# A change to a kernel

A Trainium2 kernel in Tile for eight cores. Each change is traced through the code before it is run; then its result is given, and at the end why.

## The inputs

From the reference program:

~~~python
kernel_name = 'mk_prb_d1_jaxref_r4_6cadab'
~~~

The reference program's inputs, by name, type and shape, before any split over the cores:

~~~text
L0_attn_x: bfloat16 [4, 1024, 512]
L0_attn_Wq_down: bfloat16 [512, 192]
L0_attn_q_norm_w: bfloat16 [192]
L0_attn_Wq_up: bfloat16 [192, 2048]
L0_attn_Wq_pe: bfloat16 [192, 1024]
L0_attn_Wkv_down: bfloat16 [512, 128]
L0_attn_kv_norm_w: bfloat16 [128]
L0_attn_Wkv_up: bfloat16 [128, 2048]
L0_attn_Wk_pe: bfloat16 [512, 64]
L0_attn_k_pe_norm_w: bfloat16 [64]
L0_attn_Wo: bfloat16 [2048, 512]
L0_ffn_weight: bfloat16 [512, 512]
L0_ffn_rram_variation: bfloat16 [512, 512]
~~~

## The kernel

This version passes the check below.

~~~python
import ml_dtypes
import numpy as np
import concourse.bass as bass
from concourse import mybir
from concourse.libnrt import PhysicalAddress, get_dma_mask_from_physical, logical_to_physical_core_id
F32 = mybir.dt.float32
BF16 = mybir.dt.bfloat16
AF = mybir.ActivationFunctionType
ALU = mybir.AluOpType
POOL, SP = mybir.EngineType.Pool, mybir.EngineType.SP
T = 1024
D = 512
H = 16
SCALE = (128 + 64) ** (-0.5)
def input_shard_spec():
    all8 = ("core_a", "core_b", "hbm")
    return {
        "L0_attn_x": (("core_a", "core_b"), None, None),
        "L0_attn_Wq_up": (None, all8),
        "L0_attn_Wo": (all8, None),
        "L0_ffn_weight": (all8, None),
        "L0_ffn_rram_variation": (all8, None),
    }
def _tables():
    inv = (1.0 / np.float32(10000.0) ** (np.arange(0, 64, 2, dtype=np.float32) / np.float32(64))).astype(np.float32)
    pos = np.arange(T, dtype=np.float32)
    fr = np.outer(pos, inv).astype(np.float32)
    emb = np.concatenate([fr, fr], axis=-1)
    cos, sin = np.cos(emb).astype(np.float32), np.sin(emb).astype(np.float32)
    sgn = np.concatenate([-np.ones(32), np.ones(32)]).astype(np.float32)
    nat = np.zeros((2, 128, 2, 4, 64), np.float32)
    csq = np.zeros((2, 128, 512), np.float32)
    mask = np.zeros((2, 128, 2, 64), np.float32)
    for h in range(2):
        p = np.array([256 * j + 128 * b + 64 * h + r for j in range(4) for b in range(2) for r in range(64)])
        csq[h, :64] = cos[p].T
        csq[h, 64:] = sin[p].T
        nat[h, :, 0] = cos[p].reshape(4, 128, 64).transpose(1, 0, 2)
        nat[h, :, 1] = (sin * sgn)[p].reshape(4, 128, 64).transpose(1, 0, 2)
        tri = (np.arange(64)[:, None] <= np.arange(64)[None, :]).astype(np.float32)
        for b in range(2):
            mask[h, 64 * b:64 * b + 64, b] = tri
            mask[h, 64 * (1 - b):64 * (1 - b) + 64, b] = float(h)
    mq = np.full((2, 128, 2, 128), -1e30, np.float32)
    for h in range(2):
        for b in range(2):
            for t in range(b + 1):
                mq[h, 64 * b:64 * b + 64, t] = 0.0 if t < b else (mask[h, :, b].T - 1.0) * 1e30
    bf = ml_dtypes.bfloat16
    packed_mask = np.ascontiguousarray(mask.reshape(2, 128, 128).astype(bf)).view(np.float32)
    own = np.concatenate([nat.reshape(2, 128, 512), csq, packed_mask], axis=2)
    return own, np.eye(128).astype(bf), mq.reshape(2, 128, 256)
def route(arm, rank):
    lg = arm.logical - arm.logical % 8 + rank
    phys = logical_to_physical_core_id(lg, arm.node_id_4, trn_type="TRN2")
    pa = PhysicalAddress.from_phys(phys)
    return pa, get_dma_mask_from_physical(int(arm) % 128, phys)
def engines(mask, first, n):
    es = [e for e in range(16) if mask >> e & 1]
    return sum(1 << e for e in es[first:first + n])
def kernel(tc, ins, outs):
    from contextlib import ExitStack
    nc = tc.nc
    out = outs[0]
    own_np, id_np, mq_np = _tables()
    own_d = nc.inline_tensor(own_np, name="own_tables")
    id_d = nc.inline_tensor(id_np, name="ident")
    mq_d = nc.inline_tensor(mq_np, name="cmask_q")
    nc.scalar.preload_act_table_set("natural_log_exp_and_others")
    with ExitStack() as es:
        cp = es.enter_context(tc.sbuf_pool(name="const", bufs=1))
        ep = es.enter_context(tc.sbuf_pool(name="early", bufs=1))
        ap_ = es.enter_context(tc.sbuf_pool(name="attn", bufs=1))
        psS = es.enter_context(tc.psum_pool(name="psS", bufs=2))
        psG = es.enter_context(tc.psum_pool(name="psG", bufs=4))
        recv = cp.tile([128, 4, 256], BF16, name="recv")
        wqaG = cp.tile([128, 8, 512], BF16, name="wqaG")
        woG = cp.tile([128, 8, 1280], BF16, name="woG")
        every = [cp.tile([128, 8, 512], BF16, name=f"every{j}") for j in range(4)]
        redo = [nc.dram_tensor(f"redo{j}", [128, 8, 512], BF16) for j in range(4)]
        flags = cp.tile([2, 8, 16], F32, name="flags")
        cc = es.enter_context(tc.collective(
            replica_groups=[list(range(8))],
            shared_outs=[recv[:], wqaG[:], woG[:], flags[:]] + [e[:] for e in every + redo], sems=9))
        body(nc, tc, cc, ins, out, cp, ep, ap_, psS, psG, recv, wqaG, woG, every, redo, flags, own_d, id_d, mq_d)
def body(nc, tc, cc, ins, out, cp, ep, ap_, psS, psG, recv, wqaG, woG, every, redo, flags, own_d, id_d, mq_d):
        s_kv, s_wqa, s_wo, s_flag, s_redo, *s_out = cc.sems
        x = ins["L0_attn_x"]
        pid = nc.sync.partition_id()
        half = pid % 2
        xown = cp.tile([128, 4, 512], BF16, name="xown")
        wd = ep.tile([128, 4, 384], BF16, name="wd")
        wkv = ep.tile([128, 2, 128], BF16, name="wkv")
        wqup = ep.tile([128, 2, 256], BF16, name="wqup")
        wo = ep.tile([128, 2, 512], BF16, name="wo")
        fw = ep.tile([64, 512], BF16, name="fw")
        fr = ep.tile([64, 512], BF16, name="fr")
        wper = ep.tile([128, 2, 16, 64], BF16, name="wper", tag="wper")
        wpe = cp.tile([128, 2, 16, 2, 64], BF16, name="wpe")
        ident = cp.tile([128, 128], BF16, name="ident")
        own = cp.tile([128, 1088], F32, name="own")
        nat = own[:, 0:512].rearrange("p (a i d) -> p a i d", a=2, d=64)
        csq = own[:, 512:1024]
        maskt = own[:, 1024:1088].bitcast(BF16).rearrange("p (a d) -> p a d", a=2)
        qnw = cp.tile([128, 2], BF16, name="qnw")
        kvw = cp.tile([128, 1], BF16, name="kvw")
        kpw = cp.tile([128, 64], BF16, name="kpw")
        qnwf = cp.tile([128, 2], F32, name="qnwf")
        kvwf = cp.tile([128, 1], F32, name="kvwf")
        eps = cp.tile([128, 2], F32, name="eps")
        nc.gpsimd.memset(eps[:, 0:1], 1e-5)
        nc.gpsimd.memset(eps[:, 1:2], 1e-6)
        nc.vector.memset(wqup[96:128, :, :], 0.0)
        nc.vector.memset(wpe[96:128, :, :, :, :], 0.0)
        nc.gpsimd.memset(qnw[:], 0.0)
        xo = x[0].rearrange("(j b h r) d -> b h r j d", b=2, h=2, r=64)
        def ld(e, o, i):
            return e.dma_start(o, i)
        ld(nc.scalar, ident[:], id_d[:, :])
        ld(nc.scalar, wqup[0:96], ins["L0_attn_Wq_up"].rearrange("(c p) n -> p c n", p=96))
        ld(nc.scalar, wd[:, :, 128:192], ins["L0_attn_Wk_pe"].rearrange("(k p) n -> p k n", p=128))
        ld(nc.scalar, wd[:, :, 0:128], ins["L0_attn_Wkv_down"].rearrange("(k p) n -> p k n", p=128))
        for b2 in range(2):
            ld(nc.sync, xown[64 * b2:64 * b2 + 64, :, :], xo[b2, bass.ds(half, 1)].squeeze(0))
        ld(nc.sync, wkv[:], ins["L0_attn_Wkv_up"].rearrange("c (a r d) -> r c a d", a=2, r=8)[bass.ds(pid, 1)].squeeze(0))
        ld(nc.sync, wd[:, :, 192:384], ins["L0_attn_Wq_down"].rearrange("(k p) n -> p k n", p=128))
        ld(nc.gpsimd, qnw[0:96], ins["L0_attn_q_norm_w"].rearrange("(c p) -> p c", p=96))
        ld(nc.gpsimd, kvw[:], ins["L0_attn_kv_norm_w"][:].unsqueeze(1))
        ld(nc.gpsimd, kpw[:], ins["L0_attn_k_pe_norm_w"][:].unsqueeze(0).to_broadcast([128, 64]))
        ld(nc.sync, own[:], own_d[bass.ds(half, 1)].squeeze(0))
        ld(nc.sync, wper[0:96], ins["L0_attn_Wq_pe"].rearrange("(c p) (h d) -> p c h d", p=96, d=64))
        ld(nc.sync, wo[:], ins["L0_attn_Wo"].rearrange("(h p) n -> p h n", p=128))
        ld(nc.sync, fw[:], ins["L0_ffn_weight"][:, :])
        ld(nc.sync, fr[:], ins["L0_ffn_rram_variation"][:, :])
        def act_copy(o, i, scale=None):
            if scale is None:
                nc.scalar.copy(o, i)
            else:
                nc.scalar.activation(o, i, AF.Copy, scale=scale)
        def dve_copy(o, i, scale=None):
            if scale is None:
                nc.vector.tensor_copy(o, i)
            else:
                nc.vector.tensor_scalar(o, i, scale, None, ALU.mult)
        cnt = [0]
        def ev(o, i, scale=None):
            cnt[0] += 1
            (act_copy if cnt[0] % 2 else dve_copy)(o, i, scale)
        wkT = ep.tile([128, 2, 128], BF16, name="wkT")
        wqT = ep.tile([128, 4, 128], BF16, name="wqT")
        pt = psG.tile([128, 4, 128], BF16, name="pt", tag="g")
        for i in range(2):
            nc.tensor.transpose(pt[:, i, :], wkv[:, i, :], ident[:])
        act_copy(wkT[:], pt[:, 0:2, :])
        pt = psG.tile([128, 4, 128], BF16, name="pt", tag="g")
        for c in range(2):
            for i in range(2):
                nc.tensor.transpose(pt[:, 2 * c + i, :], wqup[:, c, 128 * i:128 * i + 128], ident[:])
        dve_copy(wqT[:], pt[:])
        pw = psG.tile([128, 512], F32, name="pw", tag="g")
        for i in range(4):
            nc.tensor.matmul(pw[:, 128 * i:128 * i + 128], wqT[:, i, :], wkT[:, 0, :], start=(i == 0), stop=(i == 3))
        wqaS = ep.tile([128, 512], BF16, name="wqaS")
        act_copy(wqaS[:], pw[:])
        cc.remote_dma_broadcast_einops(wqaG[:], wqaS[:], remote_sem=s_wqa, repeat="R p f -> S p R f")
        cc.wait_inc(s_wqa, 16, acquire=[wqaG[:]])
        ckvT = cp.tile([128, 4, 2, 128], BF16, name="ckvT")
        kpeT = cp.tile([128, 4, 2, 128], BF16, name="kpeT")
        cqT = cp.tile([128, 2, 512], BF16, name="cqT")
        ckv1 = cp.tile([128, 4, 2, 130], BF16, name="ckv1")
        kn = ep.tile([128, 4, 64], F32, name="kn")
        stg = ep.tile([128, 4, 256], BF16, name="stg")
        nc.gpsimd.memset(ckv1[:, :, :, 128:130], 1.0)
        mv = ep.tile([128, 4, 2], F32, name="mv")
        lt = ep.tile([128, 4], F32, name="lt")
        rst = ep.tile([128, 4], F32, name="rst")
        ss = ep.tile([128, 4, 3], F32, name="ss")
        lt2 = ep.tile([128, 4, 3], F32, name="lt2")
        rs2 = ep.tile([128, 4, 3], F32, name="rs2")
        cqn = ep.tile([128, 4, 2, 128], BF16, name="cqn")
        nc.gpsimd.memset(cqn[:, :, :, 96:128], 0.0)
        t1 = ep.tile([128, 4, 64], F32, name="t1")
        t2 = ep.tile([128, 4, 64], F32, name="t2")
        kr = stg[:, :, 128:256]
        nc.vector.tensor_copy(qnwf[:], qnw[:])
        nc.vector.tensor_copy(kvwf[:], kvw[:])
        def rms(pd, j, s):
            a, b = ((0, 128), (128, 192), (192, 384))[s]
            sq = ep.tile([128, 192], BF16, name="sqj", tag="sqj", bufs=2)
            nc.scalar.activation(sq[:, 0:b - a], pd[:, a:b], AF.Square, scale=float((b - a) ** -0.5), accum_out=ss[:, j, s:s + 1])
        pds = []
        for q in range(2):
            js = slice(2 * q, 2 * q + 2)
            for j in (2 * q, 2 * q + 1):
                st = ep.tile([128, 6], F32, name="st", tag="st", bufs=4)
                nc.vector.bn_stats(st[:], xown[:, j, :])
                nc.vector.bn_aggr(mv[:, j, :], st[:])
            nc.scalar.activation(lt[:, js], mv[:, js, 1], AF.Ln, bias=eps[:, 0:1])
            nc.scalar.activation(rst[:, js], lt[:, js], AF.Exp, scale=-0.5)
        for q in range(2):
            js = slice(2 * q, 2 * q + 2)
            for j in (2 * q, 2 * q + 1):
                xn = ep.tile([128, 512], BF16, name="xn", tag="xn", bufs=4)
                nc.vector.tensor_scalar(xn[:], xown[:, j, :], mv[:, j, 0:1], rst[:, j:j + 1], ALU.subtract, ALU.mult)
                pt = psS.tile([128, 4, 128], BF16, name="pt", tag="ps")
                for k in range(4):
                    nc.tensor.transpose(pt[:, k, :], xn[:, 128 * k:128 * k + 128], ident[:])
                xT = ep.tile([128, 4, 128], BF16, name="xT", tag="xT", bufs=4)
                ev(xT[:], pt[:])
                pd = psG.tile([128, 512], F32, name="pd", tag="g")
                for k in range(4):
                    nc.tensor.matmul(pd[:, 0:384], xT[:, k, :], wd[:, k, :], start=(k == 0), stop=(k == 3))
                for s in (2, 0, 1):
                    rms(pd, j, s)
                pds.append(pd)
        for q in range(2):
            js = slice(2 * q, 2 * q + 2)
            nc.scalar.activation(lt2[:, js], ss[:, js], AF.Ln, bias=eps[:, 1:2])
            nc.scalar.activation(rs2[:, js], lt2[:, js], AF.Exp, scale=-0.5)
            for j in (2 * q, 2 * q + 1):
                nc.vector.tensor_scalar(cqn[:, j, :, 0:96], pds[j][:, 192:384].rearrange("p (c d) -> p c d", c=2), rs2[:, j, 2:3], None, ALU.mult)
            pt = psS.tile([128, 2, 2, 128], BF16, name="pt", tag="ps")
            for c in range(2):
                for t in range(2):
                    nc.tensor.transpose(pt[:, c, t, :], cqn[:, 2 * q + t, c, :], ident[:])
            for c in range(2):
                (act_copy if c else dve_copy)(cqT[:, c, 256 * q:256 * q + 256], pt[:, c].rearrange("p a b -> p (a b)"), qnwf[:, c:c + 1])
            for j in (2 * q, 2 * q + 1):
                act_copy(stg[:, j, 0:128], pds[j][:, 0:128], rs2[:, j, 0:1])
                nc.vector.scalar_tensor_tensor(kn[:, j, :], pds[j][:, 128:192], rs2[:, j, 1:2], kpw[:], ALU.mult, ALU.mult)
        nc.vector.tensor_tensor(t1[:], kn[:], nat[:, 0], ALU.mult)
        nc.gpsimd.tensor_tensor(t2[:, :, 0:32], kn[:, :, 32:64], nat[:, 1, :, 0:32], ALU.mult)
        nc.gpsimd.tensor_tensor(t2[:, :, 32:64], kn[:, :, 0:32], nat[:, 1, :, 32:64], ALU.mult)
        nc.vector.tensor_tensor(kr[:, :, 0:64], t1[:], t2[:], ALU.add)
        nc.vector.tensor_copy(kr[:, :, 64:96], kr[:, :, 32:64])
        nc.vector.tensor_scalar(kr[:, :, 96:128], kr[:, :, 0:32], -1.0, None, ALU.mult)
        for arm in tc.SwitchCoreId([POOL], n=256):
            pa, msk = route(arm, arm.logical % 8 ^ 1)
            cc.remote_dma_fused([
                bass.RemoteDMATransfer(
                    dma_engine_mask=engines(msk, 8 * b2, 8),
                    srcs=[stg[64 * b2:64 * b2 + 64]],
                    dsts=[bass.Dst(recv[64 * (1 - b2):64 * (1 - b2) + 64], rid=pa.rid, pnc=pa.pnc, write_sem=s_kv.sem)],
                    alu_op=bass.HOSTGEN_ALU_COPY)
                for b2 in range(2)])
        cc.wait_inc(s_kv, 16, acquire=[recv[:]])
        for dd in range(2):
            (nc.gpsimd if dd else nc.vector).tensor_copy(wpe[0:96, :, :, dd, :], wper[0:96])
        def key_side(src, b0):
            for b2 in range(2):
                p = 64 * (b2 ^ b0)
                nc.vector.tensor_copy(ckv1[p:p + 64, :, b2, 0:128], src[p:p + 64, :, 0:128])
            for dst, lo, sc in ((ckvT, 0, kvwf[:, 0:1]), (kpeT, 128, None)):
                pt = psS.tile([128, 4, 2, 64], BF16, name="pt", tag="ps")
                for j in range(4):
                    nc.tensor.transpose(pt[:, j].rearrange("p a b -> p (a b)"), src[:, j, lo:lo + 128], ident[:])
                for b2 in range(2):
                    p = 64 * (b2 ^ b0)
                    ev(dst[:, :, b2, p:p + 64], pt[:, :, b2 ^ b0, :], sc)
        qa = cp.tile([128, 16, 512], BF16, name="qa")
        qp = cp.tile([128, 16, 512], BF16, name="qp")
        def qproj(h, pool=psG, tag="g"):
            pa_ = pool.tile([128, 512], F32, name="pqa", tag=tag)
            pp = pool.tile([128, 512], F32, name="pqp", tag=tag)
            for c in range(2):
                nc.tensor.matmul(pa_[:], wqaG[:, h // 2, 256 * c + 128 * (h % 2):256 * c + 128 * (h % 2) + 128], cqT[:, c, :],
                                 start=(c == 0), stop=(c == 1))
            for c in range(2):
                nc.tensor.matmul(pp[:], wpe[:, c, h].rearrange("p a b -> p (a b)"), cqT[:, c, :], start=(c == 0), stop=(c == 1))
            nc.scalar.copy(qa[:, h, :], pa_[:])
            return nc.vector.tensor_tensor(qp[:, h, :], pp[:], csq, ALU.mult).ins
        qproj(0)
        qproj(1)
        key_side(stg, 0)
        for h in range(2, 6):
            qproj(h)
        woS = ep.tile([128, 1280], BF16, name="woS")
        wr = ep.tile([128, 512], BF16, name="wr")
        nc.gpsimd.memset(wr[64:128, :], 0.0)
        pw = psS.tile([128, 1024], F32, name="ps", tag="ps")
        for e in range(2):
            nc.tensor.matmul(pw[:, 512 * e:512 * e + 512], wkT[:, 1, :], wo[:, e, :], start=True, stop=True)
        ev(woS[:, 0:1024], pw[:], kvwf[:, 0:1])
        fa = ep.tile([64, 512], F32, name="fa")
        fb = ep.tile([64, 512], F32, name="fb")
        nc.vector.tensor_scalar(fa[:], fw[:], 0.2, 0.6, ALU.is_gt, ALU.mult)
        nc.vector.tensor_scalar(fb[:], fw[:], -0.2, -0.6, ALU.is_lt, ALU.mult)
        nc.gpsimd.tensor_tensor(fa[:], fa[:], fb[:], ALU.add)
        nc.gpsimd.tensor_tensor(wr[0:64, :], fa[:], fr[:], ALU.add)
        pt = psG.tile([128, 4, 128], BF16, name="pt", tag="g")
        for c in range(4):
            nc.tensor.transpose(pt[:, c, :], wr[:, 128 * c:128 * c + 128], ident[:])
        ev(woS[:, 1024:1280].rearrange("p (a b) -> p a b", b=64), pt[:, :, 0:64])
        cc.remote_dma_broadcast_einops(woG[:], woS[:], remote_sem=s_wo, repeat="R p f -> S p R f")
        cc.wait_inc(s_wo, 16, acquire=[woG[:]])
        key_side(recv, 1)
        for h in range(6, 10):
            qproj(h)
        xqT = cp.tile([128, 4, 512], BF16, name="xqT")
        thr = ep.tile([128, 2, 4], F32, name="thr")
        std = ep.tile([128, 4], F32, name="std")
        def ffn_x():
            nc.scalar.activation(std[:], lt[:], AF.Exp, scale=0.5)
            nc.vector.scalar_tensor_tensor(thr[:, 0], std[:], 0.33, mv[:, :, 0], ALU.mult, ALU.add)
            nc.vector.scalar_tensor_tensor(thr[:, 1], std[:], -0.33, mv[:, :, 0], ALU.mult, ALU.add)
        def ffn_tr(j):
            lo = ep.tile([128, 512], BF16, name="xlo", tag="xlo", bufs=2)
            xq = ep.tile([128, 512], BF16, name="xq", tag="xq", bufs=2)
            nc.vector.tensor_scalar(lo[:], xown[:, j, :], thr[:, 1, j:j + 1], None, ALU.is_lt)
            nc.vector.scalar_tensor_tensor(xq[:], xown[:, j, :], thr[:, 0, j:j + 1], lo[:], ALU.is_gt, ALU.subtract)
            pt = psG.tile([128, 4, 128], BF16, name="pt", tag="g")
            for c in range(4):
                nc.tensor.transpose(pt[:, c, :], xq[:, 128 * c:128 * c + 128], ident[:])
            ev(xqT[:, :, 128 * j:128 * j + 128], pt[:], 0.5)
        NDG = 3
        pdg = [cp.tile([128, 2, 4, 128], BF16, name=f"pdg{i}") for i in range(NDG)]
        for t in pdg:
            nc.gpsimd.memset(t[:, 1, :, 0:64], 0.0)
        dgc = [0]
        r_all = cp.tile([128, 4, 16], F32, name="r_all")
        ones = cp.tile([128, 128], BF16, name="ones")
        nc.gpsimd.memset(ones[:], 1.0)
        def scores(j, g, c):
            ps = psS.tile([128, 1024], F32, name="ps", tag="ps")
            qs = qa[:, 4 * g:4 * g + 4, 128 * j:128 * j + 128]
            qs2 = qp[:, 4 * g:4 * g + 4, 128 * j:128 * j + 128]
            last = c == j
            for s in range(2):
                if last and s == 1:
                    o = ps[:, 512:768]
                    a, b = qs[:, :, 64:128], qs2[:, :, 64:128]
                else:
                    o = ps[:, 512 * s:512 * s + 512]
                    a, b = qs, qs2
                nc.tensor.matmul(o, ckvT[:, c, s, :], a, start=True, stop=False)
                nc.tensor.matmul(o, kpeT[:, c, s, :], b, start=False, stop=True)
            if not last:
                P = ap_.tile([128, 2, 4, 128], BF16, name="P", tag="P", bufs=4)
                nc.scalar.activation(P[:].rearrange("p a b c -> p (a b c)"), ps[:], AF.Exp, scale=SCALE)
            else:
                P = pdg[dgc[0] % NDG]
                dgc[0] += 1
                nc.scalar.activation(P[:, 0].rearrange("p b c -> p (b c)"), ps[:, 0:512], AF.Exp, scale=SCALE)
                nc.scalar.activation(P[:, 1, :, 64:128], ps[:, 512:768].rearrange("p (b c) -> p b c", c=64), AF.Exp, scale=SCALE)
                for s in range(2):
                    m = maskt[:, s].unsqueeze(1).to_broadcast([128, 4, 64])
                    nc.vector.tensor_tensor(P[:, s, :, 64 * s:64 * s + 64], P[:, s, :, 64 * s:64 * s + 64], m, ALU.mult)
            return P
        def pv(j, g, c, P, po):
            for s in range(2):
                kt = 2 * c + s
                for hh in range(4):
                    nc.tensor.matmul(po[hh // 2][:, (hh % 2) * 129:(hh % 2) * 129 + 129], P[:, s, hh, :], ckv1[:, c, s, 0:129],
                                     start=(kt == 0 and hh % 2 == 0), stop=(kt == 2 * j + 1 and hh % 2 == 1))
        def norm(j, g, po):
            on = ap_.tile([128, 4, 128], BF16, name="on", tag="on", bufs=3)
            for e in range(2):
                pv4 = po[e][:, 0:258].rearrange("p (b c) -> p b c", c=129)
                r = r_all[:, j, 4 * g + 2 * e:4 * g + 2 * e + 2]
                nc.vector.reciprocal(r, pv4[:, :, 128])
                nc.vector.tensor_tensor(on[:, 2 * e:2 * e + 2, :], pv4[:, :, 0:128], r.unsqueeze(2).to_broadcast([128, 2, 128]), ALU.mult)
            return on
        def otrans(on):
            pt = psG.tile([128, 4, 128], BF16, name="pt", tag="g")
            for hh in range(4):
                nc.tensor.transpose(pt[:, hh, :], on[:, hh, :], ident[:])
            oT = ap_.tile([128, 4, 128], BF16, name="oT", tag="oT", bufs=4)
            ev(oT[:], pt[:])
            return oT
        def oproj(j, g, oT, pm):
            for hh in range(4):
                nc.tensor.matmul(pm[:], oT[:, hh, :], woG[:, (4 * g + hh) // 2, 512 * (hh % 2):512 * (hh % 2) + 512], start=(g == 0 and hh == 0), stop=False)
        def residual(j, pm):
            for k in range(4):
                nc.tensor.matmul(pm[:], xqT[:, k, 128 * j:128 * j + 128], woG[:, :, 1024 + 64 * k:1088 + 64 * k], start=False, stop=(k == 3))
            res = ap_.tile([128, 512], BF16, name="res", tag="res", bufs=2)
            nc.vector.tensor_tensor(res[:], pm[:], xown[:, j, :], ALU.add)
            return res
        def finish(j, pm):
            res = residual(j, pm)
            ev_t = every[j]
            for arm in tc.SwitchCoreId([POOL, SP], n=256):
                rank = arm.logical % 8
                pa, msk = route(arm, 0)
                cc.remote_dma(ev_t[:, rank, :], res[:], remote_sem=s_out[j], pid=pa.pnc, routing_id=pa.rid,
                              dma_engine_mask=engines(msk, 0, 8))
                if rank == 0:
                    cc.wait_inc(s_out[j], 64, acquire=[ev_t[:]])
                    store(j, ev_t)
        def store(j, src):
            orr = out.rearrange("b (j b2 h r) d -> j b2 h r b d", b2=2, h=2, r=64)
            e4 = src[:].rearrange("p (b h) d -> p b h d", h=2)
            for b2 in range(2):
                for h in range(2):
                    eng = nc.sync if h else nc.gpsimd
                    eng.dma_start(orr[j, b2, h], e4[64 * b2:64 * b2 + 64, :, h, :])
        R_LO, R_HI = 1e-20, 1e20
        def guard_flag():
            g1 = cp.tile([128, 64], BF16, name="g1")
            g2 = cp.tile([128, 64], BF16, name="g2")
            rf = r_all[:].rearrange("p a b -> p (a b)")
            nc.vector.tensor_scalar(g1[:], rf, R_LO, None, ALU.is_gt)
            nc.vector.scalar_tensor_tensor(g2[:], rf, R_HI, g1[:], ALU.is_lt, ALU.mult)
            pf = psG.tile([128, 512], F32, name="pf", tag="g")
            nc.tensor.matmul(pf[:, 0:64], ones[:], g2[:], start=True, stop=True)
            tot = cp.tile([2, 1], F32, name="tot")
            nc.vector.tensor_reduce(tot[:], pf[0:2, 0:64], mybir.AxisListType.X, ALU.add)
            flag = cp.tile([2, 16], F32, name="flag")
            nc.vector.tensor_scalar(flag[:], tot[:].to_broadcast([2, 16]), -1.0, 8192.0, ALU.mult, ALU.add)
            cc.remote_dma_broadcast_einops(flags[:], flag[:], remote_sem=s_flag, repeat="R p f -> S p R f")
            cc.wait_inc(s_flag, 16, acquire=[flags[:]])
        def guard_reg():
            bad = cp.tile([2, 1], mybir.dt.int32, name="bad")
            nc.vector.tensor_reduce(bad[:], flags[:, :, 0], mybir.AxisListType.X, ALU.max)
            return nc.values_load(bad[0:1, 0:1], min_val=0, max_val=8192)
        def redo_attention():
            mq = ep.tile([128, 256], F32, name="mq")
            nc.sync.dma_start(mq[:], mq_d[bass.ds(half, 1)].squeeze(0))
            sm = ep.tile([128, 1024], F32, name="sm", tag="wper")
            mx = cp.tile([128, 4], F32, name="mx")
            for j in range(4):
                nk = 256 * (j + 1)
                pm = psG.tile([128, 512], F32, name="pm", tag="g")
                for h in range(16):
                    ps = psS.tile([128, 1024], F32, name="ps", tag="ps")
                    for lo in range(0, nk, 512):
                        n = min(512, nk - lo)
                        for i, (q, k) in enumerate(((qa, ckvT), (qp, kpeT))):
                            nc.tensor.matmul(ps[:, lo:lo + n], q[:, h, 128 * j:128 * j + 128],
                                             k[:].rearrange("p a b c -> p (a b c)")[:, lo:lo + n], start=(i == 0), stop=(i == 1))
                    if j:
                        nc.vector.tensor_copy(sm[:, 0:nk - 256], ps[:, 0:nk - 256])
                    nc.vector.tensor_tensor(sm[:, nk - 256:nk], ps[:, nk - 256:nk], mq[:], ALU.add)
                    nc.vector.tensor_reduce(mx[:, 0:1], sm[:, 0:nk], mybir.AxisListType.X, ALU.max)
                    nc.vector.tensor_scalar(mx[:, 1:2], mx[:, 0:1], -SCALE, None, ALU.mult)
                    P = ap_.tile([128, 8, 128], BF16, name="Pr", tag="P", bufs=4)
                    nc.scalar.activation(P[:].rearrange("p a b -> p (a b)")[:, 0:nk], sm[:, 0:nk], AF.Exp, scale=SCALE,
                                         bias=mx[:, 1:2], accum_out=mx[:, 2:3])
                    nc.vector.reciprocal(mx[:, 3:4], mx[:, 2:3])
                    po = psG.tile([128, 512], F32, name="po", tag="g")
                    PT = ap_.tile([128, 8, 128], BF16, name="PT", tag="P", bufs=4)
                    for i in range(0, 2 * j + 2, 2):
                        pt = psG.tile([128, 4, 128], BF16, name="pt", tag="g")
                        for e in range(2):
                            nc.tensor.transpose(pt[:, e, :], P[:, i + e, :], ident[:])
                        dve_copy(PT[:, i:i + 2, :], pt[:, 0:2, :])
                    for i in range(2 * j + 2):
                        nc.tensor.matmul(po[:, 0:128], PT[:, i, :], ckv1[:, i // 2, i % 2, 0:128], start=(i == 0), stop=(i == 2 * j + 1))
                    on = ap_.tile([128, 4, 128], BF16, name="on", tag="on", bufs=3)
                    nc.vector.tensor_scalar(on[:, 0, :], po[:, 0:128], mx[:, 3:4], None, ALU.mult)
                    pt = psG.tile([128, 4, 128], BF16, name="pt", tag="g")
                    nc.tensor.transpose(pt[:, 0, :], on[:, 0, :], ident[:])
                    dve_copy(on[:, 1, :], pt[:, 0, :])
                    nc.tensor.matmul(pm[:], on[:, 1, :], woG[:, h // 2, 512 * (h % 2):512 * (h % 2) + 512], start=(h == 0), stop=False)
                res = residual(j, pm)
                cc.remote_dma_broadcast_einops(redo[j][:], res[:], remote_sem=s_redo, repeat="R p f -> S p R f")
            cc.wait_inc(s_redo, 64, acquire=[e[:] for e in redo])
            for j in range(4):
                store(j, redo[j])
        units = [(j, g) for j in (3, 2, 1, 0) for g in range(4)]
        chunks = [(j, g, c) for (j, g) in units for c in range(j + 1)]
        for h in range(10, 16):
            late = qproj(h)
        with tc.issue_after(late):
            ffn_x()
        Ps = {}
        pos = {}
        pms = {}
        pend = []
        Ps[chunks[0]] = scores(*chunks[0])
        for n, ch in enumerate(chunks):
            j, g, c = ch
            if n + 1 < len(chunks):
                Ps[chunks[n + 1]] = scores(*chunks[n + 1])
            if c == 0:
                pos[(j, g)] = [psG.tile([128, 512], F32, name="po", tag="g") for _ in range(2)]
            pv(j, g, c, Ps.pop(ch), pos[(j, g)])
            if j == 3 and g == 2:
                with tc.issue_after(late):
                    ffn_tr(c)
            if c == j:
                pend.append((j, g, norm(j, g, pos.pop((j, g)))))
            if n == len(chunks) - 1:
                guard_flag()
            while pend and ((c >= 1 or j == 0) and pend[0][:2] != (j, g) or n == len(chunks) - 1):
                jj, gg, onn = pend.pop(0)
                oT = otrans(onn)
                if gg == 0:
                    pms[jj] = psG.tile([128, 512], F32, name="pm", tag="g")
                oproj(jj, gg, oT, pms[jj])
                if gg == 3:
                    finish(jj, pms.pop(jj))
        bad = guard_reg()
        with tc.If(bad > 0):
            redo_attention()
~~~

## The check

Each version is built for the chip and then run in the instruction-level simulator with its race detector on. The run must end, and the outputs must be finite and agree with the reference within bounds. A version can fail by a data race, a semaphore race, a deadlock, NaN or inf, wrong values, a read of memory that it has not written, or a refusal by the build. The simulator fills memory that was never written with NaN and refuses most reads of bytes that still belong to an earlier tile. Tile gives a tile its slot at its first write; tiles of one tag take their slots in the order in which the code first writes them, while other ready work may be reordered; a deadlock over slots is found when the kernel is built. The race detector takes semaphore waits and drains, with what follows from them, as order. Queue order serves between TensorE's matmuls and transposes, except in the row-tile case below; on another engine it does not order a compute instruction's write after an earlier compute instruction's read, whatever the distance. It also counts as data races, when nothing orders them, two engines on one PSUM bank and 32-partition quadrant, reads included; two matmuls from different row tiles of one tiling mode into one bank and quadrant; and two Pool instructions in which different Q7 cores both read or both write the same 16 partitions, the cores being counted from each operand's start partition. A wait on an engine's compute instruction covers its earlier compute instructions. Most reads of SBUF or PSUM bytes last written under another tensor's name are refused, padding included.

## Change 1, to the kernel above

~~~diff
--- before.py
+++ after.py
@@ -76,15 +76,19 @@
         recv = cp.tile([128, 4, 256], BF16, name="recv")
         wqaG = cp.tile([128, 8, 512], BF16, name="wqaG")
         woG = cp.tile([128, 8, 1280], BF16, name="woG")
-        every = [cp.tile([128, 8, 512], BF16, name=f"every{j}") for j in range(4)]
+        every = [cp.tile([128, 8, 512 if j < 4 else 256], BF16, name=f"every{j}") for j in range(1, 6)]
+        every.insert(0, None)
         redo = [nc.dram_tensor(f"redo{j}", [128, 8, 512], BF16) for j in range(4)]
         flags = cp.tile([2, 8, 16], F32, name="flags")
         cc = es.enter_context(tc.collective(
             replica_groups=[list(range(8))],
-            shared_outs=[recv[:], wqaG[:], woG[:], flags[:]] + [e[:] for e in every + redo], sems=9))
+            shared_outs=[recv[:], wqaG[:], woG[:], flags[:]] + [e[:] for e in every[1:] + redo], sems=10))
         body(nc, tc, cc, ins, out, cp, ep, ap_, psS, psG, recv, wqaG, woG, every, redo, flags, own_d, id_d, mq_d)
 def body(nc, tc, cc, ins, out, cp, ep, ap_, psS, psG, recv, wqaG, woG, every, redo, flags, own_d, id_d, mq_d):
-        s_kv, s_wqa, s_wo, s_flag, s_redo, *s_out = cc.sems
+        s_kv, s_wqa, s_wo, s_flag, s_redo, s_l0, s_l1, *s_out = cc.sems
+        s_out = [None] + s_out
+        s_last = [s_l0, s_l1]
+        lastb = every[4:6]
         x = ins["L0_attn_x"]
         pid = nc.sync.partition_id()
         half = pid % 2
@@ -132,6 +136,11 @@
         ld(nc.sync, wo[:], ins["L0_attn_Wo"].rearrange("(h p) n -> p h n", p=128))
         ld(nc.sync, fw[:], ins["L0_ffn_weight"][:, :])
         ld(nc.sync, fr[:], ins["L0_ffn_rram_variation"][:, :])
+        warm = ep.tile([128, 512], BF16, name="warm", tag="xn", bufs=4)
+        nc.vector.memset(warm[:], 0.0)
+        pwm = psS.tile([128, 1024], F32, name="ps", tag="ps")
+        for _ in range(18):
+            nc.tensor.matmul(pwm[:, 0:512], warm[:, 0:128], warm[:], start=True, stop=True)
         def act_copy(o, i, scale=None):
             if scale is None:
                 nc.scalar.copy(o, i)
@@ -367,33 +376,40 @@
             oT = ap_.tile([128, 4, 128], BF16, name="oT", tag="oT", bufs=4)
             ev(oT[:], pt[:])
             return oT
-        def oproj(j, g, oT, pm):
+        def ffn_mm(j, pm, c0, c1):
+            f = woG[:, :, 1024:1280].rearrange("p r (k o) -> p k r o", k=4)
+            for k in range(4):
+                nc.tensor.matmul(pm[:, c0:c1], xqT[:, k, 128 * j:128 * j + 128], f[:, k, c0 // 64:c1 // 64, :], start=(k == 0), stop=False)
+        def oproj(j, g, oT, pm, c0, c1):
             for hh in range(4):
-                nc.tensor.matmul(pm[:], oT[:, hh, :], woG[:, (4 * g + hh) // 2, 512 * (hh % 2):512 * (hh % 2) + 512], start=(g == 0 and hh == 0), stop=False)
-        def residual(j, pm):
-            for k in range(4):
-                nc.tensor.matmul(pm[:], xqT[:, k, 128 * j:128 * j + 128], woG[:, :, 1024 + 64 * k:1088 + 64 * k], start=False, stop=(k == 3))
-            res = ap_.tile([128, 512], BF16, name="res", tag="res", bufs=2)
-            nc.vector.tensor_tensor(res[:], pm[:], xown[:, j, :], ALU.add)
-            return res
-        def finish(j, pm):
-            res = residual(j, pm)
-            ev_t = every[j]
+                nc.tensor.matmul(pm[:, c0:c1], oT[:, hh, :], woG[:, (4 * g + hh) // 2, 512 * (hh % 2) + c0:512 * (hh % 2) + c1],
+                                 start=False, stop=(g == 3 and hh == 3))
+        res_t = {}
+        def residual(j, pm, c0=0, c1=512):
+            if c0 == 0:
+                res_t[j] = ap_.tile([128, 512], BF16, name="res", tag="res", bufs=2)
+            r = res_t[j] if c1 - c0 == 512 else ap_.tile([128, c1 - c0], BF16, name="resh", tag=f"res{c0}", bufs=1)
+            nc.vector.tensor_tensor(r[:], pm[:, c0:c1], xown[:, j, c0:c1], ALU.add)
+            return r
+        def finish(j, pm, c0=0, c1=512, dst=None, sem=None):
+            res = residual(j, pm, c0, c1)
+            dst = every[j] if dst is None else dst
+            sem = s_out[j] if sem is None else sem
             for arm in tc.SwitchCoreId([POOL, SP], n=256):
                 rank = arm.logical % 8
                 pa, msk = route(arm, 0)
-                cc.remote_dma(ev_t[:, rank, :], res[:], remote_sem=s_out[j], pid=pa.pnc, routing_id=pa.rid,
+                cc.remote_dma(dst[:, rank, :], res[:], remote_sem=sem, pid=pa.pnc, routing_id=pa.rid,
                               dma_engine_mask=engines(msk, 0, 8))
                 if rank == 0:
-                    cc.wait_inc(s_out[j], 64, acquire=[ev_t[:]])
-                    store(j, ev_t)
-        def store(j, src):
+                    cc.wait_inc(sem, 64, acquire=[dst[:]])
+                    store(j, dst, c0, c1)
+        def store(j, src, c0=0, c1=512):
             orr = out.rearrange("b (j b2 h r) d -> j b2 h r b d", b2=2, h=2, r=64)
             e4 = src[:].rearrange("p (b h) d -> p b h d", h=2)
             for b2 in range(2):
                 for h in range(2):
                     eng = nc.sync if h else nc.gpsimd
-                    eng.dma_start(orr[j, b2, h], e4[64 * b2:64 * b2 + 64, :, h, :])
+                    eng.dma_start(orr[j, b2, h][:, :, c0:c1], e4[64 * b2:64 * b2 + 64, :, h, :])
         R_LO, R_HI = 1e-20, 1e20
         def guard_flag():
             g1 = cp.tile([128, 64], BF16, name="g1")
@@ -421,6 +437,7 @@
             for j in range(4):
                 nk = 256 * (j + 1)
                 pm = psG.tile([128, 512], F32, name="pm", tag="g")
+                ffn_mm(j, pm, 0, 512)
                 for h in range(16):
                     ps = psS.tile([128, 1024], F32, name="ps", tag="ps")
                     for lo in range(0, nk, 512):
@@ -451,7 +468,7 @@
                     pt = psG.tile([128, 4, 128], BF16, name="pt", tag="g")
                     nc.tensor.transpose(pt[:, 0, :], on[:, 0, :], ident[:])
                     dve_copy(on[:, 1, :], pt[:, 0, :])
-                    nc.tensor.matmul(pm[:], on[:, 1, :], woG[:, h // 2, 512 * (h % 2):512 * (h % 2) + 512], start=(h == 0), stop=False)
+                    nc.tensor.matmul(pm[:], on[:, 1, :], woG[:, h // 2, 512 * (h % 2):512 * (h % 2) + 512], start=False, stop=(h == 15))
                 res = residual(j, pm)
                 cc.remote_dma_broadcast_einops(redo[j][:], res[:], remote_sem=s_redo, repeat="R p f -> S p R f")
             cc.wait_inc(s_redo, 64, acquire=[e[:] for e in redo])
@@ -475,7 +492,7 @@
             if c == 0:
                 pos[(j, g)] = [psG.tile([128, 512], F32, name="po", tag="g") for _ in range(2)]
             pv(j, g, c, Ps.pop(ch), pos[(j, g)])
-            if j == 3 and g == 2:
+            if j == 3 and g == 0:
                 with tc.issue_after(late):
                     ffn_tr(c)
             if c == j:
@@ -485,11 +502,16 @@
             while pend and ((c >= 1 or j == 0) and pend[0][:2] != (j, g) or n == len(chunks) - 1):
                 jj, gg, onn = pend.pop(0)
                 oT = otrans(onn)
+                last = jj == 0
+                parts = ((0, 256), (256, 512)) if last else ((0, 512),)
                 if gg == 0:
-                    pms[jj] = psG.tile([128, 512], F32, name="pm", tag="g")
-                oproj(jj, gg, oT, pms[jj])
-                if gg == 3:
-                    finish(jj, pms.pop(jj))
+                    pms[jj] = [psG.tile([128, 512], F32, name="pm", tag="g") for _ in parts]
+                    for pm, (c0, c1) in zip(pms[jj], parts):
+                        ffn_mm(jj, pm, c0, c1)
+                for e, (pm, (c0, c1)) in enumerate(zip(pms[jj], parts)):
+                    oproj(jj, gg, oT, pm, c0, c1)
+                    if gg == 3:
+                        finish(jj, pm, c0, c1, *((lastb[e], s_last[e]) if last else ()))
         bad = guard_reg()
         with tc.If(bad > 0):
             redo_attention()
~~~

### Trace

1. The diff, in order.
 - `every` becomes `[None, every1..every5]`; 4 and 5 are 256 wide. `sems` goes from 9 to 10, and `shared_outs` takes `every[1:]`.
 - `s_l0, s_l1` are unpacked, with `s_out = [None] + s_out`, `s_last` and `lastb = every[4:6]`.
 - `warm` (tag "xn"), `pwm` (psS tag "ps") and 18 matmuls are added.
 - `ffn_mm` starts the pm group; `oproj` takes columns and always has `start=False`.
 - `residual`, `finish` and `store` take column ranges; new tags are "res0" and "res256".
 - In the redo path, `ffn_mm` comes first and stop falls at h == 15.
 - `ffn_tr` moves from g == 2 to g == 0.
 - The drain loop uses two pm tiles for jj == 0.

2. Semaphore count and indices. `s_kv, s_wqa, s_wo, s_flag, s_redo, s_l0, s_l1, *s_out` takes seven of ten, leaving three. After the prepend, `s_out[1..3]` are real and `s_out[0]` is None. Is None ever used? For jj == 0 the call passes `lastb[e], s_last[e]`, so `dst is None` and `sem is None` are both false. For jj = 3, 2, 1 the defaults select `every[j]` and `s_out[j]`. No None reaches an instruction.

3. Semaphore values. Each sender uses `engines(msk, 0, 8)`, eight engines. Eight ranks with eight increments give 64, matching `cc.wait_inc(sem, 64, ...)`. The halves have separate semaphores, so an increment for columns 256:512 cannot fill the first wait. Each semaphore has one wait, on rank 0.

4. Can rank 0's wait in the first half block block the second half? Its own send precedes the wait, and the other ranks send without waiting there. They may first need rank 0's flag broadcast, but `guard_flag()` is traced before the drain of (0,2) and (0,3). The wait for half A depends on no half B send. No cycle is formed.

5. Warm-up. `nc.vector.memset(warm[:], 0.0)` writes all 512 columns before the matmuls read them. `pwm[:, 0:512]` is one bank of a two-bank slot. All 18 matmuls run on TensorE with full rows, start and stop set, so they are ordered with each other. Does reuse leak? The next "ps" tiles are transposes and matmuls, which write before they are read, and no line reads `pwm`. Tag "xn" now has five tiles in four slots; the last `xn` waits for an earlier tile's readers, which come earlier in program order. The sizes agree: 1024 bytes each.

6. xqT before its new readers. `ffn_mm(3, ...)` first runs when (3,0) is popped. The condition `c >= 1` with `pend[0][:2] != (j, g)` puts this at chunk (3,1,1). `ffn_tr(c)` runs at (3,0,0) to (3,0,3), filling columns 0:128 up to 384:512. All four blocks are therefore traced first. The `thr` source, `ffn_x()`, is traced before the chunk loop, and `late` precedes both, so `issue_after` creates no backward edge.

7. Tag "g" slots, four of one bank each.
 - Chunks (3,0,c): two `po` and one `pt` give three.
 - Chunk (3,1,1): two `po`, one `pt`, then `pm` give four, and `pt` frees after its copy.
 - Chunk (2,0,1): two `po`, `pm3`, `pt` give four; `finish(3)` then frees `pm3`.
 - Chunk (0,0,0): `norm` comes before the pop of (1,3), so `po` can free; `pm1` ends in `finish`.
 - Chunk (0,1,0): `po` ×2, `norm`, then `pt`, `pmA`, `pmB`. Earlier holders are released by lines already traced.

8. The tight stretch. Does holding `pmA` and `pmB` starve the rest? At (0,2,0) the two remaining slots take `po` ×2; `norm` frees them before `pt` of (0,1) needs one. At (0,3,0) `po` ×2 need `pt` released, and its `ev` comes earlier. `pf` in `guard_flag` follows `norm`. The two `pt` of the drain come one after the other. At (0,3), part A runs `oproj` and `finish`, then part B. Every wait is on an earlier line, so no slot cycle appears.

9. Accumulation. `ffn_mm` has `start=(k == 0)`, so the first matmul into each pm bank clears its bits; the Trainium skill's PSUM page says that clear covers the whole 2 KiB bank in the written quadrants. Would part B's start wipe part A's bits? They are separate tiles, each bank-sized, in separate slots. For j = 0 there are 4 ffn and 16 head matmuls per half; stop falls at `g == 3 and hh == 3`. `residual` reads only the written `pm[:, c0:c1]`.

10. Operand shapes. `f` is [128, 4, 8, 64]. `f[:, k, 0:4, :]` gives 256 columns for output 0:256, and `4:8` gives ranks 4 to 7 for 256:512, matching column = 64·rank + o. For the full width it equals the old slice `1024 + 64 * k:1088 + 64 * k`. The head operand shifts by c0 inside the same 512 block.

11. `residual` tiles. For c0 = 0, c1 = 256, `res_t[0]` is created but not written; a tile takes a slot at its first write, so nothing occupies "res". The half uses "res0", and c0 = 256 uses "res256"; neither indexes `res_t`, since the conditional is lazy. Each is wholly written by the vector add before the remote copy. A VectorE add with one PSUM input and one SBUF input is legal.

12. Stores. `orr[j, b2, h][:, :, c0:c1]` is [64, 4, 256] and `e4[..., h, :]` from the narrow buffer is [64, 4, 256]. The two halves write disjoint output columns. `acquire=[dst[:]]` precedes the reads, and all eight rank slices are sent.

13. Redo path. `ffn_mm(j, pm, 0, 512)` starts the group, sixteen heads add, and `residual(j, pm)` takes the full path and sets `res_t[j]`. One pm, one po and one pt fit in four slots. Space: the receive buffers stay at 32 KiB per partition and "res0"/"res256" add 1 KiB, a small growth.

14. Forecast. The riskiest new access is the pair of pm banks held for j = 0 beside `po` and `pt`; `norm` being traced before each `otrans` closes it. The unwritten `res_t[0]` and unread `pwm` remain mild unknowns of the builder. A pass is expected.

Verdict before the run: it passes the check (chance of passing: 85 in 100).

### Result

The version passed the check.

## Why change 1 passed

A near version read memory that it had not written, or went out of bounds:

~~~text
concourse.bass_interp.WorkerFailure: Worker process crashed during simulation: 4 (exit code 1)
Worker 4 raised RuntimeError: Attempt to read data for sbuf tensor xqT_750 (id: 81) accessed memory that's uninitialized
~~~

From that version to this one:

~~~diff
--- before.py
+++ after.py
@@ -493,5 +493,5 @@
                 pos[(j, g)] = [psG.tile([128, 512], F32, name="po", tag="g") for _ in range(2)]
             pv(j, g, c, Ps.pop(ch), pos[(j, g)])
-            if j == 3 and g == 2:
+            if j == 3 and g == 0:
                 with tc.issue_after(late):
                     ffn_tr(c)
~~~

The near version broke on the order of `xqT`. In the kernel before the change its only reader was `residual`, which `finish` reaches at `gg == 3`. For j = 3 that is chunk (2,0,1), after `ffn_tr` had run in the four chunks of (3,2).

This change moves the read into `ffn_mm`, which runs at `gg == 0`. (3,0) joins `pend` at chunk (3,0,3), where `pend[0][:2] != (j, g)` is false. Chunk (3,1,0) fails `c >= 1`, so the first pop comes at (3,1,1). There the four matmuls read `xqT[:, k, 384:512]`.

`if j == 3 and g == 0:` traces `ffn_tr(0)` to `ffn_tr(3)` in chunks (3,0,0) to (3,0,3), so all 512 columns have a writer first.

The near version differs only in `g == 2`. Its block for j = 3 would be written at (3,2,3), after the read at (3,1,1), so a write traced later gives that read nothing to wait for. Its message names `xqT` as uninitialized. It names no instruction, but `ffn_mm` holds the only reads of `xqT`.

The rule, from the check and the message: most reads of bytes never written are refused, and this matmul's read of `xqT` is one of them.

On a chip. No chip run of this version is shown, and a pass in the simulator leaves that open.

The trace in hindsight. The forecast was right. Step 6 decided it: it places the first `ffn_mm(3, ...)` at (3,1,1) and the four `ffn_tr` calls at (3,0,0) to (3,0,3), which recounts correctly. Step 14 ranked "the pair of pm banks held for j = 0" as riskiest, while the near version failed at the access of step 6. The result settles the two doubts left there: neither the unwritten `res_t[0]` nor the unread `pwm` is refused. It also bears out the conclusion of steps 7 and 8 that no slot cycle appears, since a slot deadlock would have stopped the build; it does not show the counts themselves. Step 3's eight engines rest on a mask whose contents are not printed. Whether the redo branch was taken is not shown.

To carry over. When a change moves a group's closing matmuls to its start, find the first loop trip that now reads their operand, and check that every write of that operand is traced in an earlier trip.
